# A change to a kernel

A Trainium2 kernel in raw Bass. Each change is traced through the code before it is run; then its result is given, and at the end why.

## The inputs

From the reference program:

~~~python
kernel_name = 'mk_gnn_ffn_d1_gnn_r64_74f551'
~~~

The reference program's inputs, by name, type and shape:

~~~text
x: float32 [50000, 256]
src: int32 [12500]
dst: int32 [12500]
L0_gnn_Wl1: float32 [256, 256]
L0_gnn_Wr1: float32 [256, 256]
L0_gnn_att1: float32 [4, 64]
L0_gnn_b1: float32 [256]
L0_gnn_Wl2: float32 [256, 256]
L0_gnn_Wr2: float32 [256, 256]
L0_gnn_att2: float32 [4, 64]
L0_gnn_b2: float32 [256]
L0_ffn_sW1: float32 [256, 256]
L0_ffn_sb1: float32 [256]
L0_ffn_sW2: float32 [256, 128]
L0_ffn_sb2: float32 [128]
L0_ffn_sW3: float32 [128, 256]
L0_ffn_sb3: float32 [256]
L0_ffn_eW1: float32 [4, 256, 128]
L0_ffn_eb1: float32 [4, 128]
L0_ffn_eW2: float32 [4, 128, 64]
L0_ffn_eb2: float32 [4, 64]
L0_ffn_eW3: float32 [4, 64, 256]
L0_ffn_eb3: float32 [4, 256]
L0_ffn_gW: float32 [256, 4]
L0_ffn_gb: float32 [4]
~~~

## The kernel

This version passes the check below. Parts that the changes do not touch are left out, as marked.

~~~python
from contextlib import ExitStack
import concourse.bass as bass
# ... lines 3 to 8 stand in the diff
P = 128
F = 256
KC = F // P
J = 4
G = P * J
H, C = 4, 64
SLOTS = 2
BIG = 1e30
LN_EPS = 1e-5
DEN_EPS = 1e-16
SLOPE = 0.2
NE = 4
# ... lines 21 to 25 left out
        self.nodes, self.edges = nodes, edges
        self.groups, self.tiles = -(-nodes // G), -(-edges // P)
def run(eng, pairs, steps):
    aheads = [ahead for _, ahead in steps]
    groups = 2 * pairs
    first = 1 - min(0, *aheads) // 2
    end = (groups - 1 - max(0, *aheads)) // 2
    def at(k, slot):
        for step, ahead in steps:
            step(k + (slot + ahead) // 2, (slot + ahead) % 2)
    def apart(g):
        for step, ahead in steps:
            if 0 <= g + ahead < groups:
                step((g + ahead) // 2, (g + ahead) % 2)
    for g in range(-max(aheads), 2 * first):
        apart(g)
    assert first < end
    with eng.Fori(first, end) as k:
        for slot in range(SLOTS):
            at(k, slot)
    for g in range(2 * end, groups - min(0, *aheads)):
        apart(g)
def done(g):
    return g + SLOTS
def start_counts(nc, semaphores, counts):
    with nc.Block() as block:
        @block.sync
        def _(sp):
            for semaphore in semaphores:
                sp.sem_clear(semaphore)
            for count in counts:
                sp.sem_inc(count, SLOTS - 1)
def wait_apart(eng, m, semaphore, value):
    eng.wait_ge(semaphore, value)
# ... lines 60 to 65 stand in the diff
    def sb(name, shape, dt=F32):
        return ctx.enter_context(nc.sbuf_tensor(name, shape, dt))
    nt = m.tiles
    m.ident = sb("ident", [P, P])
    m.minus_half = sb("minus_half", [P, 2 * J])
# ... lines 71 to 77 stand in the diff
    m.sw2 = sb("sw2", [P, KC, P])
    m.ew2 = sb("ew2", [P, NE, EH2])
# ... lines 80 to 83 left out
    m.gw = sb("gw", [P, KC, NE])
# ... lines 85 to 97 left out
    loaded = nc.alloc_semaphore("setup_loaded")
    idx_loaded = nc.alloc_semaphore("setup_idx_loaded")
    cleared = nc.alloc_semaphore("setup_cleared")
    m.passed = nc.alloc_semaphore("passed")
    ident_ready = nc.alloc_semaphore("setup_ident_ready")
    rows_ready = nc.alloc_semaphore("setup_rows_ready")
# ... lines 104 to 115 stand in the diff
        (m.sw2[:, :, :], a["L0_ffn_sW2"].rearrange("(c p) n -> p c n", p=P)),
        (m.ew2[:, :, :], a["L0_ffn_eW2"].rearrange("e p n -> p e n")),
        (m.sw3[:, :], a["L0_ffn_sW3"]),
        (m.b3[0:NE, :], a["L0_ffn_eb3"]),
        (m.b3[NE:NE + 1, :], a["L0_ffn_sb3"].partition_broadcast(1)),
        (m.gw[:, :, :], a["L0_ffn_gW"].rearrange("(c p) n -> p c n", p=P)),
        (m.gb[:, :], a["L0_ffn_gb"].partition_broadcast(P)),
# ... lines 123 to 126 left out
    for e in range(NE):
        plain.append((m.w1[:, :, (2 + e) * P:(3 + e) * P], a["L0_ffn_eW1"][e].rearrange("(c p) n -> p c n", p=P)))
# ... lines 129 to 134 stand in the diff
        (m.scr_rows[0:full, 1, :], dst[0:full * P].rearrange("(t p) -> t p", p=P)),
        (m.scr_rows[0:full, 2, :], dst[1:full * P + 1].rearrange("(t p) -> t p", p=P)),
        (m.scr_rows[full:full + 1, 0, 0:tail], src[full * P:m.edges].partition_broadcast(1)),
        (m.scr_rows[full:full + 1, 1, 0:tail], dst[full * P:m.edges].partition_broadcast(1)),
        (m.scr_rows[full:full + 1, 2, 0:tail - 1], dst[full * P + 1:m.edges].partition_broadcast(1)),
        (m.dst_row[:, 1:1 + m.edges], dst.partition_broadcast(P)),
    ]
    with nc.psum_tensor("ps_cols", [P, 3, nt], F32) as ps_cols, nc.Block() as block:
        @block.sync
        def _(sp):
# ... lines 145 to 154 stand in the diff
            pool.memset(m.last_row_ones[:, :], 0.0).then_inc(step, 1)
            pool.memset(m.tie[:, :, :], 1.0).then_inc(step, 1)
# ... lines 157 to 162 left out
            pool.affine_select(out=m.ident[:, :], in_=m.ident[:, :], compare_op=ALU.not_equal, fill=1.0, base=0,
                               pattern=[[-1, P]], channel_multiplier=1).then_inc(ident_ready, 1)
# ... lines 165 to 168 left out
            pool.wait_ge(step, 7)
        @block.vector
# ... lines 171 to 178 stand in the diff
            dve.tensor_copy(m.scr_cols[:, :, :], ps_cols[:, :, :]).then_inc(cols_ready, 1)
            dve.wait_ge(cols_ready, 2)
# ... lines 181 to 187 left out
            dve.scalar_tensor_tensor(out=m.put_col[:, :], in0=m.scr_a[:, :], scalar=float(m.nodes), in1=m.scr_cols[:, 1, :],
                                     op0=ALU.mult, op1=ALU.add).then_inc(cols_ready, 1)
            dve.tensor_scalar(m.carry_pen[:, :], m.carry_pen[:, :], -1.0, BIG, ALU.add, ALU.mult).then_inc(cols_ready, 1)
            dve.wait_ge(cols_ready, 9)
        @block.tensor
        def _(pe):
            pe.wait_ge(ident_ready, 1)
            pe.wait_ge(rows_ready, 2)
# ... lines 196 to 202 stand in the diff
    with ExitStack() as ctx:
        def sb(n, shape, dt=F32):
            return ctx.enter_context(nc.sbuf_tensor(name + n, shape, dt))
        semaphores = []
        def sem(n):
            semaphores.append(ctx.enter_context(nc.semaphore(name + n)))
            return semaphores[-1]
        x = sb("x", [P, SLOTS, J, F])
        side = sb("side", [P, SLOTS, J, F])
        stats = sb("stats", [P, SLOTS, J, 6])
        moments = sb("moments", [P, SLOTS, J, 2])
        var = sb("var", [P, SLOTS, J])
        rstd = sb("rstd", [P, SLOTS, J])
        xt = sb("xt", [P, SLOTS, KC, G])
# ... lines 217 to 219 left out
        ps_t = [ctx.enter_context(nc.psum_tensor(f"{name}ps_t{i}", [P, KC, G], F32)) for i in range(SLOTS)]
        ps_o = [ctx.enter_context(nc.psum_tensor(f"{name}ps_o{i}", [P, J, F], F32)) for i in range(SLOTS)]
# ... lines 222 to 227 stand in the diff
         xt_ready, product_ready, z_ready, low_ready, exp_ready, res_ready) = counts
        rows_of = side if norm else x
        start_counts(nc, semaphores, counts)
        with nc.Block() as block:
            @block.sync
            def _(sp):
                def load(k, slot):
                    g = 2 * k + slot
                    start = group_rows(m.nodes, g, m.groups)
                    sp.wait_ge(rows_ready if norm else turned, done(g - SLOTS))
                    sp.dma_start(x[:, slot, :, :], nodes_of(feed, start)).then_inc(x_loaded[slot], 16)
# ... lines 239 to 245 stand in the diff
                    g = 2 * k + slot
                    dve.wait_ge(x_loaded[slot], 16 * k + 16)
                    for j in range(J):
                        last = dve.bn_stats(stats[:, slot, j, :], x[:, slot, j, :])
                    last.then_inc(stats_ready, 1)
                    dve.wait_ge(rstd_ready, done(g - SLOTS))
                    wait_apart(dve, m, stats_ready, done(g))
                    for j in range(J):
                        last = dve.bn_aggr(moments[:, slot, j, :], stats[:, slot, j, :])
                    last.then_inc(moments_ready, 1)
                def normalise(k, slot):
# ... lines 257 to 262 stand in the diff
                    last.then_inc(rows_ready, 1)
                def biased(k, slot):
                    g = 2 * k + slot
                    bias = m.b_gat[layer][:, :].unsqueeze(1).broadcast_to([P, J, F])
                    dve.wait_ge(res_ready, done(g - SLOTS))
                    dve.wait_ge(product_ready, done(g))
                    dve.tensor_tensor(z[:, slot, :, :], ps_o[slot][:, :, :], bias, ALU.add).then_inc(z_ready, 1)
                def elu(k, slot):
# ... lines 271 to 273 left out
                    dve.scalar_tensor_tensor(out=res[:, slot, :, :], in0=ps_o[slot][:, :, :], scalar=-1.0,
                                             in1=z[:, slot, :, :], op0=ALU.add, op1=ALU.max).then_inc(res_ready, 1)
# ... lines 276 to 286 left out
            def _(pool):
                def scales(k, slot):
                    g = 2 * k + slot
                    pool.wait_ge(moments_ready, done(g))
                    pool.tensor_tensor(var[:, slot, :], moments[:, slot, :, 1], m.ln_eps[:, 0:J], ALU.add).then_inc(var_ready, 1)
                    pool.wait_ge(rows_ready, done(g - SLOTS))
                    pool.wait_ge(var_ready, done(g))
                    pool.tensor_tensor(rstd[:, slot, :], var[:, slot, :], m.minus_half[:, 0:J], ALU.pow).then_inc(rstd_ready, 1)
# ... lines 295 to 302 left out
            def _(pe):
                def turn(k, slot):
# ... lines 305 to 314 left out
                def product(k, slot):
# ... lines 316 to 323 left out
                run(pe, pairs, [(product, 0), (turn, 2)])
            @block.scalar
            def _(act):
                def evacuate(k, slot):
                    g = 2 * k + slot
                    act.wait_ge(turned, done(g))
                    act.wait_ge(product_ready, done(g - SLOTS))
                    act.activation(xt[:, slot, :, :], ps_t[slot][:, :, :], ACT.Copy).then_inc(xt_ready, 1)
# ... lines 332 to 338 stand in the diff
                    g = 2 * k + slot
                    act.wait_ge(exp_ready, done(g - SLOTS))
                    act.wait_ge(z_ready, done(g))
                    act.activation(low[:, slot, :, :], z[:, slot, :, :], ACT.Relu, scale=-1.0).then_inc(low_ready, 1)
                    act.wait_ge(low_ready, done(g))
                    act.activation(ps_o[slot][:, :, :], low[:, slot, :, :], ACT.Exp, scale=-1.0).then_inc(exp_ready, 1)
                if norm:
                    run(act, pairs, [(exps, 0), (evacuate, 3), (store, 0)])
                else:
                    run(act, pairs, [(evacuate, 2), (store, 0)])
                for slot in range(SLOTS):
                    act.wait_ge(stored[slot], 16 * pairs)
def attend_edges(nc, m, layer, feed, resid, out):
    pairs = m.tiles // 2
    name = f"e{layer}_"
    norm = layer == 0
    W = H * (C + 1)
    with ExitStack() as ctx:
        def sb(n, shape, dt=F32):
            return ctx.enter_context(nc.sbuf_tensor(name + n, shape, dt))
        def ps(n, shape):
            return ctx.enter_context(nc.psum_tensor(name + n, shape, F32))
        semaphores = []
        def sem(n):
            semaphores.append(ctx.enter_context(nc.semaphore(name + n)))
            return semaphores[-1]
        def heads(ap):
            return ap.unsqueeze(2).broadcast_to([ap.shape[0], H, C])
        src_idx = sb("src_idx", [P, SLOTS, 1], I32)
        dst_idx = sb("dst_idx", [P, SLOTS, 1], I32)
# ... lines 369 to 388 stand in the diff
        ex = sb("ex", [P, SLOTS, 4 * H])
        v = sb("v", [P, H, C + 1])
        carried = sb("carried", [P, H, C + 1])
        state = sb("state", [P, SLOTS, W + H])
# ... lines 393 to 396 left out
        both = sb("both", [P, F])
        z = sb("z", [P, SLOTS, F])
        low = sb("low", [P, SLOTS, F])
        res = sb("res", [P, SLOTS, F]) if norm else z
        ps_t = ps("ps_t", [P, 2, KC, P])
        ps_m = [ps(f"ps_m{i}", [P, 4, F]) for i in range(SLOTS)]
        ps_e = ps("ps_e", [P, 2 * F])
        ps_c = ps("ps_c", [P, W + H])
# ... lines 405 to 412 stand in the diff
        init = sem("init")
        def size(t):
            return m.edges - t * P if isinstance(t, int) and t == m.tiles - 1 else P
        start_counts(nc, semaphores, s.values())
        with nc.Block() as block:
            @block.gpsimd
            def _(pool):
# ... lines 420 to 426 stand in the diff
                    for i, idx in ((0, src_idx), (1, dst_idx)):
# ... lines 428 to 441 stand in the diff
                    wait_apart(pool, m, s["z"], done(t - SLOTS))
                    pool.tensor_copy(res_idx[:, slot, :], m.dst_col[:, bass.ds(t, 1)]).then_inc(s["resid_idx"], 1)
                    wait_apart(pool, m, s["resid_idx"], done(t))
                    pool.indirect_dma_start(out=resid_rows[0:p, slot, :], out_offset=None, in_=resid[:, :],
                                            in_offset=bass.IndirectOffsetOnAxis(ap=res_idx[0:p, slot, :], axis=0)
                                            ).then_inc(gathered[2][slot], 16)
                def combine(k, slot):
                    t = 2 * k + slot
                    p = size(t)
                    pool.wait_ge(s["coef"], done(t))
                    sums = state[0:p, slot, 0:W].rearrange("p (h c) -> p h c", h=H)[:, :, 0:C]
# ... lines 453 to 456 left out
                    pool.tensor_tensor(both[0:p, :], sum_part[0:p, :], loop_part[0:p, slot, :], ALU.add).then_inc(s["both"], 1)
# ... lines 458 to 465 left out
                    else:
                        pool.tensor_tensor(low[0:p, slot, :], both[0:p, :], m.b_gat[layer][0:p, :], ALU.add).then_inc(s["zb"], 1)
                        pool.wait_ge(gathered[2][slot], 16 * k + 16)
                        pool.wait_ge(s["zb"], done(t))
                        pool.tensor_tensor(target, low[0:p, slot, :], resid_rows[0:p, slot, :], ALU.add).then_inc(s["z"], 1)
                def scatter(k, slot):
                    t = 2 * k + slot
                    p = size(t)
                    wait_apart(pool, m, scattered[slot], 16 * k)
                    pool.tensor_copy(put_idx[:, slot, :], m.put_col[:, bass.ds(t, 1)]).then_inc(s["put"], 1)
                    pool.wait_ge(s["res"] if norm else s["z"], done(t))
                    wait_apart(pool, m, s["put"], done(t))
                    pool.indirect_dma_start(out=out[:, :], out_offset=bass.IndirectOffsetOnAxis(ap=put_idx[0:p, slot, :], axis=0),
# ... lines 479 to 513 stand in the diff
                    top = state[0:p, slot, W:W + H]
                    dve.wait_ge(s["carry"], done(t))
                    dve.wait_ge(s["tile_max"], done(t))
                    pen_t = m.carry_pen[0:p, bass.ds(t, 1)]
                    dve.scalar_tensor_tensor(out=top, in0=ps_c[0:p, W:W + H], scalar=pen_t, in1=tile_max[0:p, slot, :],
                                             op0=ALU.add, op1=ALU.max).then_inc(s["max"], 1)
                    dve.wait_ge(s["ex"], done(t - 1))
                    dve.wait_ge(s["max"], done(t))
                    dve.tensor_tensor(loop_max[0:p, :], top, logits[0:p, slot, H:2 * H], ALU.max).then_inc(s["arg0"], 1)
# ... lines 523 to 529 left out
                def pre_activations(k, slot):
                    t = 2 * k + slot
                    p = size(t)
                    dve.wait_ge(s["tile_max"], done(t - 1))
                    dve.wait_ge(s["left"], done(t))
                    right = ps_m[slot][0:p, 3, :].unsqueeze(1).broadcast_to([p, 2, F])
                    dve.tensor_tensor(ps_e[0:p, :].rearrange("p (i f) -> p i f", i=2), left[0:p, slot, :, :], right,
                                      ALU.add).then_inc(s["pre"], 1)
                def weigh(k, slot):
                    t = 2 * k + slot
                    p = size(t)
                    dve.wait_ge(s["sums"], done(t - 1))
                    dve.wait_ge(s["ex"], done(t))
                    dve.tensor_tensor(v[0:p, :, 0:C], ps_m[slot][0:p, 1, :].rearrange("p (h c) -> p h c", h=H),
                                      heads(ex[0:p, slot, 0:H]), ALU.mult)
                    dve.tensor_copy(v[0:p, :, C], ex[0:p, slot, 0:H]).then_inc(s["v"], 1)
                    dve.wait_ge(s["state"], done(t - 1))
# ... lines 547 to 574 stand in the diff
                    dve.wait_ge(s["coef"], done(t - 1))
                    dve.tensor_tensor(den[0:p, 0, :], dens, a, ALU.mult).then_inc(s["den0"], 1)
                    dve.wait_ge(s["den0"], done(t))
                    dve.scalar_tensor_tensor(out=den[0:p, 1, :], in0=den[0:p, 0, :], scalar=DEN_EPS, in1=b,
                                             op0=ALU.add, op1=ALU.add).then_inc(s["den1"], 1)
# ... lines 580 to 582 left out
                    dve.tensor_tensor(coef[0:p, slot, 0:H], a, den[0:p, 0, :], ALU.mult)
                    dve.tensor_tensor(coef[0:p, slot, H:2 * H], b, den[0:p, 0, :], ALU.mult).then_inc(s["coef"], 1)
                    dve.wait_ge(s["coef"], done(t))
                    dve.tensor_tensor(loop_part[0:p, slot, :].rearrange("p (h c) -> p h c", h=H),
                                      ps_m[slot][0:p, 2, :].rearrange("p (h c) -> p h c", h=H),
                                      heads(coef[0:p, slot, H:2 * H]), ALU.mult).then_inc(s["loop_part"], 1)
                def group(k, slot):
                    t = 2 * k + slot
                    p = size(t)
# ... lines 592 to 606 stand in the diff
                    dve.wait_ge(s["res"], done(t - SLOTS))
                    dve.wait_ge(s["z"], done(t))
                    dve.tensor_scalar(low[0:p, slot, :], z[0:p, slot, :], 0.0, None, ALU.min).then_inc(s["low"], 1)
                def elu(k, slot):
                    t = 2 * k + slot
                    p = size(t)
                    dve.wait_ge(scattered[slot], 16 * k)
                    dve.wait_ge(s["exp"], done(t))
# ... lines 615 to 625 stand in the diff
                    t = 2 * k + slot
                    pe.wait_ge(init, 1)
                    pe.wait_ge(s["carried"], done(t - 1))
                    pe.wait_ge(s["state"], done(t - 1))
                    pe.matmul(ps_c[:, :], lhsT=m.last_row_ones[:, :], rhs=state[:, 1 - slot, :], start=True,
                              stop=True).then_inc(s["carry"], 1)
                def turn(k, slot):
# ... lines 633 to 646 stand in the diff
                    p = size(t)
                    pe.wait_ge(s["loop_part"], done(t - SLOTS))
                    pe.wait_ge(s["xt"], done(t))
                    for i, (first, last_) in enumerate(((1, 2), (2, 4))):
                        for c in range(KC):
# ... lines 652 to 673 stand in the diff
                    t = 2 * k + slot
                    p = size(t)
# ... lines 676 to 687 stand in the diff
                    act.wait_ge(s["product"], done(t - SLOTS))
                    act.wait_ge(s["turned"], done(t))
                    act.activation(xt[:, slot, :, :, 0:p], ps_t[:, :, :, 0:p], ACT.Copy).then_inc(s["xt"], 1)
                def evacuate_left(k, slot):
                    t = 2 * k + slot
                    p = size(t)
                    act.wait_ge(s["pre"], done(t - SLOTS))
                    act.wait_ge(s["product"], done(t))
                    act.activation(left[0:p, slot, :, :], ps_m[slot][0:p, 1:3, :], ACT.Copy).then_inc(s["left"], 1)
                def low_exp(k, slot):
                    t = 2 * k + slot
# ... lines 699 to 705 stand in the diff
    with ExitStack() as ctx:
        def sb(n, shape, dt=F32):
            return ctx.enter_context(nc.sbuf_tensor(name + n, shape, dt))
        semaphores = []
        def sem(n):
            semaphores.append(ctx.enter_context(nc.semaphore(name + n)))
            return semaphores[-1]
        x = sb("x", [P, SLOTS, J, F])
        again = sb("again", [P, SLOTS, J, F])
        rows = sb("rows", [P, SLOTS, J, F])
        stats = sb("stats", [P, SLOTS, J, 6])
        moments = sb("moments", [P, SLOTS, J, 2])
        var = sb("var", [P, SLOTS, J])
        rstd = sb("rstd", [P, SLOTS, J])
        xt = sb("xt", [P, SLOTS, KC, G])
# ... lines 721 to 724 left out
        logits = sb("logits", [P, J, NE])
# ... lines 726 to 738 left out
        bank = [ctx.enter_context(nc.psum_tensor(f"{name}bank{i}", [P, G], F32)) for i in range(5)]
# ... lines 740 to 744 left out
        s = {n: sem(n) for n in ("stats", "moments", "var", "rstd", "rows", "gate_product", "logits", "top", "shifted",
                                      "exps", "total", "inverse", "gates", "compared", "tied", "beaten", "rank", "chosen", "over",
                                      "exps2", "picked", "total2", "inverse2", "weight", "spread0", "spread1", "gate_rows",
                                      "gate_t", "gated0", "gated1", "y", "res")}
        turned, xt_kept = sem("turned"), sem("xt_kept")
# ... lines 750 to 755 left out
        with nc.Block() as block:
            @block.sync
            def _(sp):
                def load(k, slot):
                    g = 2 * k + slot
                    sp.wait_ge(s["rows"], done(g - SLOTS))
                    sp.dma_start(x[:, slot, :, :], nodes_of(feed, group_rows(m.nodes, g, m.groups))).then_inc(x_loaded[slot], 16)
                def load_again(k, slot):
                    g = 2 * k + slot
                    sp.wait_ge(s["res"], done(g - SLOTS))
                    sp.dma_start(again[:, slot, :, :], nodes_of(feed, group_rows(m.nodes, g, m.groups))).then_inc(again_loaded[slot], 16)
# ... lines 767 to 773 stand in the diff
                for slot in range(SLOTS):
                    sp.wait_ge(stored[slot], 16 * pairs)
            @block.gpsimd
            def _(pool):
                def scales(k, slot):
                    g = 2 * k + slot
                    pool.wait_ge(s["moments"], done(g))
                    pool.tensor_tensor(var[:, slot, :], moments[:, slot, :, 1], m.ln_eps[:, 0:J], ALU.add).then_inc(s["var"], 1)
                    pool.wait_ge(s["rows"], done(g - SLOTS))
                    pool.wait_ge(s["var"], done(g))
                    pool.tensor_tensor(rstd[:, slot, :], var[:, slot, :], m.minus_half[:, 0:J], ALU.pow).then_inc(s["rstd"], 1)
                run(pool, pairs, [(scales, 0)])
            @block.vector
            def _(dve):
                def statistics(k, slot):
                    g = 2 * k + slot
                    dve.wait_ge(x_loaded[slot], 16 * k + 16)
                    for j in range(J):
                        last = dve.bn_stats(stats[:, slot, j, :], x[:, slot, j, :])
                    last.then_inc(s["stats"], 1)
                    dve.wait_ge(s["rstd"], done(g - SLOTS))
                    wait_apart(dve, m, s["stats"], done(g))
                    for j in range(J):
                        last = dve.bn_aggr(moments[:, slot, j, :], stats[:, slot, j, :])
                    last.then_inc(s["moments"], 1)
                def normalise(k, slot):
                    g = 2 * k + slot
                    dve.wait_ge(turned, KC * g)
                    dve.wait_ge(s["rstd"], done(g))
                    for j in range(J):
                        last = dve.tensor_scalar(rows[:, slot, j, :], x[:, slot, j, :], moments[:, slot, j, 0:1],
                                                 rstd[:, slot, j:j + 1], ALU.subtract, ALU.mult)
                    last.then_inc(s["rows"], 1)
# ... lines 807 to 838 left out
                def weights(k, slot):
# ... lines 840 to 868 left out
            def _(pe):
# ... lines 870 to 909 left out
                def turn(k, slot):
                    g = 2 * k + slot
                    pe.wait_ge(s["rows"], done(g))
                    for c in range(KC):
# ... lines 914 to 917 left out
                        last.then_inc(turned, 1)
                def turn_gates(k, slot):
# ... lines 920 to 922 left out
                    for j in range(J):
                        last = pe.transpose(bank[0][0:NE + 1, j * P:(j + 1) * P], weight[:, j, :], m.ident[:, :])
                    last.then_inc(s["gate_rows"], 1)
# ... lines 926 to 932 stand in the diff
                    pe.wait_ge(s["gate_t"], done(g))
                    for q in range(2):
                        pe.matmul(bank[1 + q][:, :], lhsT=m.over_features[:, q, :], rhs=gate_t[:, :], start=True,
# ... lines 936 to 949 stand in the diff
            def _(act):
# ... lines 951 to 985 left out
                run(act, pairs, [(keep_first_a, 0), (exp_logits, 0), (keep_first_b, 0), (exp_gates, 0), (keep_first_c, 0),
# ... lines 987 to 991 left out
def gat_ffn_program(nc, inputs, out):
    a = inputs
# ... lines 994 to 1005 stand in the diff
    import concourse.bacc as bacc
# ... lines 1007 to 1018 left out
~~~

## The check

Each version is built for the chip and then run in the instruction-level simulator with its race detector on. The run must end, and the outputs must be finite and agree with the reference within bounds. A version can fail by a data race, a semaphore race, a deadlock, NaN or inf, wrong values, a read of memory that it has not written, or a refusal by the build. The simulator fills memory that was never written with NaN and refuses most reads of bytes that still belong to an earlier tile.

## Change 1, to the kernel above

~~~diff
--- before.py
+++ after.py
@@ -3,6 +3,7 @@
 from concourse import mybir
 F32 = mybir.dt.float32
 I32 = mybir.dt.int32
+BF16 = mybir.dt.bfloat16
 ALU = mybir.AluOpType
 ACT = mybir.ActivationFunctionType
 AXX = mybir.AxisListType.X
@@ -60,6 +61,8 @@
     eng.sem_inc(m.passed, 1)
 def group_rows(n, g, groups):
     return n - G if isinstance(g, int) and g == groups - 1 else g * G
+def last_group(m, g):
+    return isinstance(g, int) and g == m.groups - 1
 def nodes_of(dram, start):
     return dram[bass.ds(start, G), :].rearrange("(p j) f -> p j f", j=J)
 def setup(nc, m, a, ctx):
@@ -71,7 +74,8 @@
     m.ln_eps = sb("ln_eps", [P, 2 * J])
     m.last_row_ones = sb("last_row_ones", [P, P])
     m.w_gat = [sb(f"w_gat{i}", [P, KC, 2 * F]) for i in range(2)]
-    m.att = [sb(f"att{i}", [P, F]) for i in range(2)]
+    m.att_cols = [sb(f"att_cols{i}", [P, KC, H]) for i in range(2)]
+    m.ident_b = sb("ident_b", [P, P], BF16)
     m.b_gat = [sb(f"b_gat{i}", [P, F]) for i in range(2)]
     m.w1 = sb("w1", [P, KC, NC1 * P])
     m.b1 = sb("b1", [P, NC1])
@@ -104,12 +108,12 @@
     cols_ready = nc.alloc_semaphore("setup_cols_ready")
     step = nc.alloc_semaphore("setup_step")
     full, tail = m.edges // P, m.edges % P
+    onto_zeros = []
     plain = [
         (m.w_gat[i][:, :, s * F:(s + 1) * F], w.rearrange("(c p) n -> p c n", p=P))
         for i in range(2) for s, w in enumerate((a[f"L0_gnn_Wl{i + 1}"], a[f"L0_gnn_Wr{i + 1}"]))
     ]
     for i in range(2):
-        plain.append((m.att[i][:, :], a[f"L0_gnn_att{i + 1}"].rearrange("h c -> (h c)").partition_broadcast(P)))
         plain.append((m.b_gat[i][:, :], a[f"L0_gnn_b{i + 1}"].partition_broadcast(P)))
     plain += [
         (m.w1[:, :, 0:2 * P], a["L0_ffn_sW1"].rearrange("(c p) n -> p c n", p=P)),
@@ -129,6 +133,10 @@
         half = slice((e % 2) * EH2, (e % 2 + 1) * EH2)
         plain.append((m.ew3[half, e // 2, :], a["L0_ffn_eW3"][e]))
         plain.append((m.b2[half, 1 + e // 2:2 + e // 2], a["L0_ffn_eb2"][e:e + 1, :].rearrange("e p -> p e")))
+    for h in range(H):
+        part = slice(h % 2 * C, (h % 2 + 1) * C)
+        for i in range(2):
+            onto_zeros.append((m.att_cols[i][part, h // 2, h:h + 1], a[f"L0_gnn_att{i + 1}"][h:h + 1, :].rearrange("h c -> c h")))
     src, dst = a["src"], a["dst"]
     indexes = [
         (m.scr_rows[0:full, 0, :], src[0:full * P].rearrange("(t p) -> t p", p=P)),
@@ -145,10 +153,13 @@
             with nc.allow_non_contiguous_dma(reason="bias columns, once"):
                 for out, in_ in plain:
                     sp.dma_start(out, in_).then_inc(loaded, 16)
-            sp.wait_ge(cleared, 2)
+            sp.wait_ge(cleared, 4)
             for out, in_ in indexes:
                 sp.dma_start(out, in_).then_inc(idx_loaded, 16)
-            sp.wait_ge(loaded, 16 * len(plain))
+            with nc.allow_non_contiguous_dma(reason="attention vectors as columns, once"):
+                for out, in_ in onto_zeros:
+                    sp.dma_start(out, in_).then_inc(loaded, 16)
+            sp.wait_ge(loaded, 16 * (len(plain) + len(onto_zeros)))
         @block.gpsimd
         def _(pool):
             pool.memset(m.ident[:, :], 0.0).then_inc(step, 1)
@@ -171,8 +182,12 @@
         def _(dve):
             dve.memset(m.scr_rows[:, :, :], -1).then_inc(cleared, 1)
             dve.memset(m.dst_row[:, :], -1).then_inc(cleared, 1)
+            for i in range(2):
+                dve.memset(m.att_cols[i][:, :, :], 0.0).then_inc(cleared, 1)
             dve.memset(m.ln_eps[:, :], LN_EPS)
             dve.memset(m.minus_half[:, :], -0.5).then_inc(rows_ready, 1)
+            dve.wait_ge(ident_ready, 1)
+            dve.tensor_copy(m.ident_b[:, :], m.ident[:, :])
             dve.wait_ge(idx_loaded, 16 * len(indexes))
             dve.tensor_copy(m.scr_rowsf[:, :, :], m.scr_rows[:, :, :]).then_inc(rows_ready, 1)
             dve.wait_ge(cols_ready, 1)
@@ -196,7 +211,7 @@
             for i in range(3):
                 last = pe.transpose(ps_cols[:, i, :], m.scr_rowsf[:, i, :], m.ident[0:nt, 0:nt])
             last.then_inc(cols_ready, 1)
-def dense(nc, m, layer, feed, resid, out):
+def dense(nc, m, layer, feed, resid, out, rows_out):
     pairs = m.groups // 2
     name = f"d{layer}_"
     norm = layer == 0
@@ -222,6 +237,7 @@
         x_loaded = [sem(f"x_loaded{i}") for i in range(SLOTS)]
         r_loaded = [sem(f"r_loaded{i}") for i in range(SLOTS)]
         stored = [sem(f"stored{i}") for i in range(SLOTS)]
+        rows_stored = [sem(f"rows_stored{i}") for i in range(SLOTS)]
         counts = [sem(n) for n in ("stats_ready", "moments_ready", "var_ready", "rstd_ready", "rows_ready", "turned",
                                    "xt_ready", "product_ready", "z_ready", "low_ready", "exp_ready", "res_ready")]
         (stats_ready, moments_ready, var_ready, rstd_ready, rows_ready, turned,
@@ -239,7 +255,18 @@
                     if not norm:
                         sp.wait_ge(z_ready, done(g - SLOTS))
                         sp.dma_start(side[:, slot, :, :], nodes_of(resid, start)).then_inc(r_loaded[slot], 16)
-                run(sp, pairs, [(load, 0)])
+                def store_rows(k, slot):
+                    g = 2 * k + slot
+                    sp.wait_ge(rows_ready, done(g))
+                    if last_group(m, g):
+                        sp.wait_ge(rows_stored[0], 16 * pairs)
+                    sp.dma_start(nodes_of(rows_out, group_rows(m.nodes, g, m.groups)), side[:, slot, :, :]).then_inc(rows_stored[slot], 16)
+                if norm:
+                    run(sp, pairs, [(load, 2), (store_rows, 0)])
+                    for slot in range(SLOTS):
+                        sp.wait_ge(rows_stored[slot], 16 * pairs)
+                else:
+                    run(sp, pairs, [(load, 0)])
             @block.vector
             def _(dve):
                 def statistics(k, slot):
@@ -257,6 +284,7 @@
                     g = 2 * k + slot
                     dve.wait_ge(rstd_ready, done(g))
                     dve.wait_ge(turned, done(g - SLOTS))
+                    dve.wait_ge(rows_stored[slot], 16 * k)
                     for j in range(J):
                         last = dve.tensor_scalar(side[:, slot, j, :], x[:, slot, j, :], moments[:, slot, j, 0:1],
                                                  rstd[:, slot, j:j + 1], ALU.subtract, ALU.mult)
@@ -332,7 +360,7 @@
                 def store(k, slot):
                     g = 2 * k + slot
                     act.wait_ge(res_ready, done(g))
-                    if isinstance(g, int) and g == m.groups - 1:
+                    if last_group(m, g):
                         act.wait_ge(stored[0], 16 * pairs)
                     act.dma_start(nodes_of(out, group_rows(m.nodes, g, m.groups)), res[:, slot, :, :]).then_inc(stored[slot], 16)
                 def exps(k, slot):
@@ -369,20 +397,15 @@
         res_idx = sb("res_idx", [P, SLOTS, 1], I32)
         put_idx = sb("put_idx", [P, SLOTS, 1], I32)
         x = sb("x", [P, SLOTS, 2, F])
-        rows = sb("rows", [P, SLOTS, 2, F]) if norm else x
         resid_rows = sb("resid_rows", [P, SLOTS, F])
-        stats = sb("stats", [P, SLOTS, 2, 6])
-        moments = sb("moments", [P, SLOTS, 2, 2])
-        var = sb("var", [P, SLOTS, 2])
-        rstd = sb("rstd", [P, SLOTS, 2])
         xt = sb("xt", [P, SLOTS, 2, KC, P])
         left = sb("left", [P, SLOTS, 2, F])
         fifth = sb("fifth", [P, 2 * F])
-        scored = sb("scored", [P, 2, F])
+        leaky = sb("leaky", [P, 2, KC, P])
+        leaky_t = sb("leaky_t", [P, 2, KC, P])
         logits = sb("logits", [P, SLOTS, 2 * H])
         same = sb("same", [P, SLOTS, P])
-        pen = sb("pen", [P, P])
-        masked = sb("masked", [P, H, P])
+        pen = sb("pen", [P, SLOTS, P], BF16)
         tile_max = sb("tile_max", [P, SLOTS, H])
         loop_max = sb("loop_max", [P, H])
         arg = sb("arg", [P, 4 * H])
@@ -405,8 +428,8 @@
         ps_n = ps("ps_n", [P, W])
         gathered = [[sem(f"gathered_{w}{i}") for i in range(SLOTS)] for w in ("src", "dst", "resid")]
         scattered = [sem(f"scattered{i}") for i in range(SLOTS)]
-        names = ("idx", "stats", "moments", "var", "rstd", "rows", "turned", "xt", "product", "left", "pre", "prelu", "leaky",
-                 "scored", "logits", "spread", "same", "pen", "masked", "tile_max", "carry", "max", "arg0", "arg", "ex",
+        names = ("idx", "turned", "xt", "product", "left", "pre", "fifth", "leaky",
+                 "leaky_turned", "leaky_t", "logit_product", "logits", "spread", "same", "pen", "tile_max", "carry", "max", "arg0", "arg", "ex",
                  "v", "carried", "sums", "state", "den0", "den1", "den2", "coef", "loop_part", "sum_part", "both", "z",
                  "low", "exp", "res", "put", "resid_idx", "zb")
         s = {n: sem(n) for n in names}
@@ -420,7 +443,7 @@
                 def gather(k, slot):
                     t = 2 * k + slot
                     p = size(t)
-                    wait_apart(pool, m, s["rows"] if norm else s["turned"], done(t - SLOTS))
+                    wait_apart(pool, m, s["turned"], done(t - SLOTS))
                     pool.tensor_copy(src_idx[:, slot, :], m.src_col[:, bass.ds(t, 1)])
                     pool.tensor_copy(dst_idx[:, slot, :], m.dst_col[:, bass.ds(t, 1)]).then_inc(s["idx"], 1)
                     wait_apart(pool, m, s["idx"], done(t))
@@ -428,14 +451,6 @@
                         pool.indirect_dma_start(out=x[0:p, slot, i, :], out_offset=None, in_=feed[:, :],
                                                 in_offset=bass.IndirectOffsetOnAxis(ap=idx[0:p, slot, :], axis=0)
                                                 ).then_inc(gathered[i][slot], 16)
-                def scales(k, slot):
-                    t = 2 * k + slot
-                    p = size(t)
-                    pool.wait_ge(s["moments"], done(t))
-                    pool.tensor_tensor(var[0:p, slot, :], moments[0:p, slot, :, 1], m.ln_eps[0:p, 0:2], ALU.add).then_inc(s["var"], 1)
-                    pool.wait_ge(s["rows"], done(t - SLOTS))
-                    pool.wait_ge(s["var"], done(t))
-                    pool.tensor_tensor(rstd[0:p, slot, :], var[0:p, slot, :], m.minus_half[0:p, 0:2], ALU.pow).then_inc(s["rstd"], 1)
                 def gather_resid(k, slot):
                     t = 2 * k + slot
                     p = size(t)
@@ -479,35 +494,13 @@
                                             in_=res[0:p, slot, :], in_offset=None, bounds_check=m.nodes - 1,
                                             oob_is_err=False).then_inc(scattered[slot], 16)
                 if norm:
-                    run(pool, pairs, [(gather, 4), (scatter, -2), (combine, 0), (scales, 3)])
+                    run(pool, pairs, [(gather, 3), (scatter, -2), (combine, 0)])
                 else:
                     run(pool, pairs, [(gather, 3), (scatter, -1), (gather_resid, 0), (combine, 0)])
                 for slot in range(SLOTS):
                     pool.wait_ge(scattered[slot], 16 * pairs)
             @block.vector
             def _(dve):
-                def statistics(k, slot):
-                    t = 2 * k + slot
-                    p = size(t)
-                    for i in range(2):
-                        dve.wait_ge(gathered[i][slot], 16 * k + 16)
-                    for i in range(2):
-                        last = dve.bn_stats(stats[0:p, slot, i, :], x[0:p, slot, i, :])
-                    last.then_inc(s["stats"], 1)
-                    dve.wait_ge(s["rstd"], done(t - SLOTS))
-                    wait_apart(dve, m, s["stats"], done(t))
-                    for i in range(2):
-                        last = dve.bn_aggr(moments[0:p, slot, i, :], stats[0:p, slot, i, :])
-                    last.then_inc(s["moments"], 1)
-                def normalise(k, slot):
-                    t = 2 * k + slot
-                    p = size(t)
-                    dve.wait_ge(s["turned"], done(t - SLOTS))
-                    dve.wait_ge(s["rstd"], done(t))
-                    for i in range(2):
-                        last = dve.tensor_scalar(rows[0:p, slot, i, :], x[0:p, slot, i, :], moments[0:p, slot, i, 0:1],
-                                                 rstd[0:p, slot, i:i + 1], ALU.subtract, ALU.mult)
-                    last.then_inc(s["rows"], 1)
                 def maxima(k, slot):
                     t = 2 * k + slot
                     p = size(t)
@@ -547,28 +540,30 @@
                     dve.tensor_tensor(carried[0:p, :, :], ps_c[0:p, 0:W].rearrange("p (h c) -> p h c", h=H),
                                       ex[0:p, slot, H:2 * H].unsqueeze(2).broadcast_to([p, H, C + 1]), ALU.mult
                                       ).then_inc(s["carried"], 1)
-                def score(k, slot):
-                    t = 2 * k + slot
-                    p = size(t)
-                    att = m.att[layer][0:p, :].unsqueeze(1).broadcast_to([p, 2, F])
-                    dve.wait_ge(s["logits"], done(t - 1))
-                    dve.wait_ge(s["prelu"], done(t))
-                    dve.tensor_tensor(ps_e[0:p, :], ps_e[0:p, :], fifth[0:p, :], ALU.max).then_inc(s["leaky"], 1)
-                    dve.wait_ge(s["leaky"], done(t))
-                    dve.tensor_tensor(scored[0:p, :, :], ps_e[0:p, :].rearrange("p (i f) -> p i f", i=2), att,
-                                      ALU.mult).then_inc(s["scored"], 1)
+                def leaky_rows(k, slot):
+                    t = 2 * k + slot
+                    p = size(t)
+                    dve.wait_ge(s["leaky_turned"], done(t - 1))
+                    dve.wait_ge(s["fifth"], done(t))
+                    dve.tensor_tensor(leaky[0:p, :, :, :].rearrange("p i c f -> p (i c f)"), ps_e[0:p, :], fifth[0:p, :],
+                                      ALU.max).then_inc(s["leaky"], 1)
+                def keep_logits(k, slot):
+                    t = 2 * k + slot
+                    p = size(t)
                     dve.wait_ge(s["arg"], done(t - SLOTS))
-                    dve.wait_ge(s["scored"], done(t))
-                    dve.reduce_sum(logits[0:p, slot, :], scored[0:p, :, :].rearrange("p i (h c) -> p (i h) c", h=H),
-                                   axis=AXX).then_inc(s["logits"], 1)
+                    dve.wait_ge(s["logit_product"], done(t))
+                    dve.tensor_copy(logits[0:p, slot, :], ps_e[0:p, 0:2 * H]).then_inc(s["logits"], 1)
                 def accumulate(k, slot):
                     t = 2 * k + slot
                     p = size(t)
                     dve.wait_ge(s["both"], done(t - SLOTS))
                     dve.wait_ge(s["carried"], done(t))
                     dve.wait_ge(s["sums"], done(t))
-                    dve.tensor_tensor(state[0:p, slot, 0:W], ps_n[0:p, :], carried[0:p, :, :].rearrange("p h c -> p (h c)"),
+                    dve.tensor_tensor(state[0:p, slot, 0:W], ps_n[0:p, 0:W], carried[0:p, :, :].rearrange("p h c -> p (h c)"),
                                       ALU.add).then_inc(s["state"], 1)
+                def coefficients(k, slot):
+                    t = 2 * k + slot
+                    p = size(t)
                     dve.wait_ge(s["state"], done(t))
                     a, b = ex[0:p, slot, 2 * H:3 * H], ex[0:p, slot, 3 * H:4 * H]
                     dens = state[0:p, slot, 0:W].rearrange("p (h c) -> p h c", h=H)[:, :, C]
@@ -592,15 +587,16 @@
                     dve.wait_ge(s["sums"], done(t - SLOTS))
                     dve.tensor_scalar(same[0:p, slot, 0:p], m.dst_row[0:p, bass.ds(t * P + 1, p)], m.dst_colf[0:p, bass.ds(t, 1)],
                                       None, ALU.is_equal).then_inc(s["same"], 1)
-                    dve.wait_ge(s["masked"], done(t - 1))
+                    dve.wait_ge(s["spread"], done(t - SLOTS))
                     dve.wait_ge(s["same"], done(t))
-                    dve.tensor_scalar(pen[0:p, 0:p], same[0:p, slot, 0:p], -1.0, BIG, ALU.add, ALU.mult).then_inc(s["pen"], 1)
+                    dve.tensor_scalar(pen[0:p, slot, 0:p], same[0:p, slot, 0:p], -1.0, BIG, ALU.add, ALU.mult).then_inc(s["pen"], 1)
+                def group_maxima(k, slot):
+                    t = 2 * k + slot
+                    p = size(t)
+                    dve.wait_ge(s["max"], done(t - SLOTS))
                     dve.wait_ge(s["spread"], done(t))
-                    dve.wait_ge(s["pen"], done(t))
-                    dve.tensor_tensor(masked[0:p, :, 0:p], ps_e[0:p, :].rearrange("p (h e) -> p h e", h=H)[:, :, 0:p],
-                                      pen[0:p, 0:p].unsqueeze(1).broadcast_to([p, H, p]), ALU.add).then_inc(s["masked"], 1)
-                    dve.wait_ge(s["masked"], done(t))
-                    dve.reduce_max(tile_max[0:p, slot, :], masked[0:p, :, 0:p], axis=AXX).then_inc(s["tile_max"], 1)
+                    dve.reduce_max(tile_max[0:p, slot, :], ps_e[0:p, :].rearrange("p (h e) -> p h e", h=H)[:, :, 0:p],
+                                   axis=AXX).then_inc(s["tile_max"], 1)
                 def low_part(k, slot):
                     t = 2 * k + slot
                     p = size(t)
@@ -615,11 +611,8 @@
                     dve.scalar_tensor_tensor(out=res[0:p, slot, :], in0=low[0:p, slot, :], scalar=-1.0, in1=z[0:p, slot, :],
                                              op0=ALU.add, op1=ALU.max).then_inc(s["res"], 1)
                 dve.memset(state[:, SLOTS - 1, :], 0.0).then_inc(init, 1)
-                if norm:
-                    run(dve, pairs, [(maxima, 0), (normalise, 2), (pre_activations, 1), (weigh, 0), (score, 1), (accumulate, 0),
-                                     (group, 1), (low_part, -1), (statistics, 3), (elu, -1)])
-                else:
-                    run(dve, pairs, [(maxima, 0), (pre_activations, 1), (weigh, 0), (score, 1), (accumulate, 0), (group, 1)])
+                run(dve, pairs, [(maxima, 0), (pre_activations, 1), (weigh, 0), (leaky_rows, 1), (accumulate, 0), (keep_logits, 1),
+                                 (coefficients, 0), (group, 2), (group_maxima, 1)] + [(low_part, -1), (elu, -1)] * norm)
             @block.tensor
             def _(pe):
                 def carry(k, slot):
@@ -633,14 +626,11 @@
                     t = 2 * k + slot
                     p = size(t)
                     pe.wait_ge(s["xt"], done(t - 1))
-                    if norm:
-                        pe.wait_ge(s["rows"], done(t))
-                    else:
-                        for i in range(2):
-                            pe.wait_ge(gathered[i][slot], 16 * k + 16)
+                    for i in range(2):
+                        pe.wait_ge(gathered[i][slot], 16 * k + 16)
                     for i in range(2):
                         for c in range(KC):
-                            last = pe.transpose(ps_t[:, i, c, 0:p], rows[0:p, slot, i, c * P:(c + 1) * P], m.ident[0:p, 0:p])
+                            last = pe.transpose(ps_t[:, i, c, 0:p], x[0:p, slot, i, c * P:(c + 1) * P], m.ident[0:p, 0:p])
                     last.then_inc(s["turned"], 1)
                 def product(k, slot):
                     t = 2 * k + slot
@@ -652,22 +642,44 @@
                             last = pe.matmul(ps_m[slot][0:p, first:last_, :], lhsT=xt[:, slot, i, c, 0:p],
                                              rhs=m.w_gat[layer][:, c, 0:(last_ - first) * F], start=c == 0, stop=c == KC - 1)
                     last.then_inc(s["product"], 1)
+                def turn_leaky(k, slot):
+                    t = 2 * k + slot
+                    p = size(t)
+                    pe.wait_ge(s["leaky"], done(t))
+                    for i in range(2):
+                        for c in range(KC):
+                            last = pe.transpose(ps_e[:, (i * KC + c) * P:(i * KC + c) * P + p], leaky[0:p, i, c, :], m.ident[0:p, 0:p])
+                    last.then_inc(s["leaky_turned"], 1)
+                def score(k, slot):
+                    t = 2 * k + slot
+                    p = size(t)
+                    pe.wait_ge(s["leaky_t"], done(t))
+                    for i in range(2):
+                        for c in range(KC):
+                            last = pe.matmul(ps_e[0:p, i * H:(i + 1) * H], lhsT=leaky_t[:, i, c, 0:p],
+                                             rhs=m.att_cols[layer][:, c, :], start=c == 0, stop=c == KC - 1)
+                    last.then_inc(s["logit_product"], 1)
                 def spread(k, slot):
                     t = 2 * k + slot
                     p = size(t)
+                    pe.wait_ge(s["pen"], done(t))
                     pe.wait_ge(s["logits"], done(t))
+                    along = ps_e[0:p, :].rearrange("p (h e) -> p h e", h=H)[:, :, 0:p]
+                    pe.matmul(along, lhsT=m.ident_b[0:p, 0:p], rhs=pen[0:p, slot, 0:p].unsqueeze(1).broadcast_to([p, H, p]),
+                              start=True, stop=False, skip_group_check=True)
                     for h in range(H):
-                        last = pe.matmul(ps_e[0:p, h * P:h * P + p], lhsT=logits[0:p, slot, h:h + 1].broadcast_to([p, p]),
-                                         rhs=m.ident[0:p, 0:p], start=True, stop=True)
+                        att = m.att_cols[layer][:, h // 2, h:h + 1].broadcast_to([P, p])
+                        last = pe.matmul(ps_e[0:p, h * P:h * P + p], lhsT=att, rhs=leaky_t[:, 0, h // 2, 0:p],
+                                         start=False, stop=h == H - 1, skip_group_check=True)
                     last.then_inc(s["spread"], 1)
                 def sums(k, slot):
                     t = 2 * k + slot
                     p = size(t)
                     pe.wait_ge(s["state"], done(t - 1))
                     pe.wait_ge(s["v"], done(t))
-                    pe.matmul(ps_n[0:p, :], lhsT=same[0:p, slot, 0:p], rhs=v[0:p, :, :].rearrange("p h c -> p (h c)"),
+                    pe.matmul(ps_n[0:p, 0:W], lhsT=same[0:p, slot, 0:p], rhs=v[0:p, :, :].rearrange("p h c -> p (h c)"),
                               start=True, stop=True).then_inc(s["sums"], 1)
-                run(pe, pairs, [(carry, 0), (turn, 2), (sums, 0), (spread, 1), (product, 2)])
+                run(pe, pairs, [(turn_leaky, 1), (sums, 0), (score, 1), (turn, 2), (spread, 1), (carry, 1), (product, 2)])
             @block.scalar
             def _(act):
                 def weights(k, slot):
@@ -676,12 +688,19 @@
                     act.wait_ge(s["coef"], done(t - SLOTS))
                     act.wait_ge(s["arg"], done(t))
                     act.activation(ex[0:p, slot, :], arg[0:p, :], ACT.Exp).then_inc(s["ex"], 1)
-                def leaky(k, slot):
-                    t = 2 * k + slot
-                    p = size(t)
+                def fifths(k, slot):
+                    t = 2 * k + slot
+                    p = size(t)
+                    act.wait_ge(s["leaky"], done(t - 1))
                     act.wait_ge(s["pre"], done(t))
-                    act.wait_ge(s["scored"], done(t - 1))
-                    act.activation(fifth[0:p, :], ps_e[0:p, :], ACT.Copy, scale=SLOPE).then_inc(s["prelu"], 1)
+                    act.activation(fifth[0:p, :], ps_e[0:p, :], ACT.Copy, scale=SLOPE).then_inc(s["fifth"], 1)
+                def evacuate_leaky(k, slot):
+                    t = 2 * k + slot
+                    p = size(t)
+                    act.wait_ge(s["spread"], done(t - 1))
+                    act.wait_ge(s["leaky_turned"], done(t))
+                    act.activation(leaky_t[:, :, :, 0:p], ps_e[:, :].rearrange("f (i c e) -> f i c e", i=2, c=KC)[:, :, :, 0:p],
+                                   ACT.Copy).then_inc(s["leaky_t"], 1)
                 def evacuate_rows(k, slot):
                     t = 2 * k + slot
                     p = size(t)
@@ -699,7 +718,7 @@
                     p = size(t)
                     act.wait_ge(s["low"], done(t))
                     act.activation(low[0:p, slot, :], low[0:p, slot, :], ACT.Exp).then_inc(s["exp"], 1)
-                run(act, pairs, [(weights, 0), (leaky, 1), (evacuate_rows, 2)] + [(low_exp, -1)] * norm + [(evacuate_left, 2)])
+                run(act, pairs, [(weights, 0), (evacuate_left, 1), (fifths, 1), (evacuate_leaky, 1), (evacuate_rows, 2)] + [(low_exp, -1)] * norm)
 def ffn(nc, m, feed, out):
     pairs = m.groups // 2
     name = "f_"
@@ -767,7 +786,7 @@
                 def store(k, slot):
                     g = 2 * k + slot
                     sp.wait_ge(s["res"], done(g))
-                    if isinstance(g, int) and g == m.groups - 1:
+                    if last_group(m, g):
                         sp.wait_ge(stored[0], 16 * pairs)
                     sp.dma_start(nodes_of(out, group_rows(m.nodes, g, m.groups)), res[:, slot, :, :]).then_inc(stored[slot], 16)
                 run(sp, pairs, [(load, 3), (load_again, 0), (store, -1)])
@@ -926,7 +945,7 @@
                 def second_layer(k, slot):
                     g = 2 * k + slot
                     pe.wait_ge(kept1, NC1 * (g + 1))
-                    pe.wait_ge(xt_kept, KC * g + KC + 1 if not last_group(g) else KC * (g + 1))
+                    pe.wait_ge(xt_kept, KC * g + KC + 1 if not last_group(m, g) else KC * (g + 1))
                     for c in range(KC):
                         last = pe.matmul(bank[3][:, :], lhsT=m.sw2[:, c, :], rhs=act1[:, c, :], start=c == 0, stop=c == KC - 1)
                     last.then_inc(made2, 1)
@@ -936,14 +955,12 @@
                                   stop=True).then_inc((s["spread0"], s["spread1"])[q], 1)
                     for q in range(2):
                         if q == 0:
-                            pe.wait_ge(xt_kept, KC * (g + 2) if not last_group(g) else KC * (g + 1))
+                            pe.wait_ge(xt_kept, KC * (g + 2) if not last_group(m, g) else KC * (g + 1))
                         for i in range(2):
                             e = 2 * q + i
                             last = pe.matmul(bank[4 if q == 0 else 0][i * EH2:(i + 1) * EH2, :], lhsT=m.ew2[:, e, :],
                                              rhs=act1[:, 2 + e, :], start=True, stop=True)
                         last.then_inc(made2, 1)
-                def last_group(g):
-                    return isinstance(g, int) and g == m.groups - 1
                 run(pe, pairs, [(gate_product, 0), (first_layer_start, 0), (third_layer, -1), (first_layer_end, 0), (turn, 1),
                                 (turn_gates, 0), (second_layer, 0)])
             @block.scalar
@@ -994,12 +1011,13 @@
     nodes, edges = a["x"].shape[0], a["src"].shape[0]
     m = Shared(nodes, edges)
     h1 = nc.dram_tensor("hidden", (nodes, F), F32, kind="Internal").ap()
+    normed = nc.dram_tensor("normed", (nodes, F), F32, kind="Internal").ap()
     x1 = nc.dram_tensor("attended", (nodes, F), F32, kind="Internal").ap()
     with ExitStack() as ctx:
         setup(nc, m, a, ctx)
-        dense(nc, m, 0, a["x"], None, h1)
-        attend_edges(nc, m, 0, a["x"], None, h1)
-        dense(nc, m, 1, h1, a["x"], x1)
+        dense(nc, m, 0, a["x"], None, h1, normed)
+        attend_edges(nc, m, 0, normed, None, h1)
+        dense(nc, m, 1, h1, a["x"], x1, None)
         attend_edges(nc, m, 1, h1, a["x"], x1)
         ffn(nc, m, x1, out)
 def kernel(**inputs):
~~~

### Trace

**Step 1. Hunks in order.**
- `BF16` and a module-level `last_group(m, g)` are added.
- Setup drops `m.att`. It adds `att_cols` [P,2,4] per layer and bf16 `ident_b`. `onto_zeros` holds eight small DMAs, `cleared` goes from 2 to 4, and the `loaded` total grows.
- `dense` gains `rows_out`, `rows_stored`, `store_rows`, SP load ahead 2, and a wait in `normalise`.
- `attend_edges` loses its normalisation and gathers `normed`. `leaky`, `leaky_t` and slotted bf16 `pen` are new; `scored` and `masked` go.
- DVE gets `leaky_rows`, `keep_logits`, `coefficients` and `group_maxima`. PE gets `turn_leaky`, `score` and a new `spread`; `carry` moves to ahead 1. ACT gets `fifths` and `evacuate_leaky`; `evacuate_left` moves to ahead 1. All `run` lists change.
- `ffn` passes `m` to `last_group`. The driver adds DRAM `normed`.

**Step 2. Setup.** Can a column DMA land before its memset? DVE increments `cleared` four times, at `scr_rows`, `dst_row` and the two `att_cols`, and SP holds at `wait_ge(cleared, 4)`. For h=3, part is 64:128 and the entry is `[64:128, 1, 3:4]`, fed by a [64,1] view. Feature 64·3+c equals 128+64+c, so the chunk and partition agree. `loaded` is read only at its full total in the printed code. `ident_b` is copied after `ident_ready`, and Pool's increment there depends on nothing from DVE. Later DVE instructions with increments follow it, before the block ends.

**Step 3. Rows stored by dense 0.** `normalise(k)` writes `side[slot]` after `turned` and `rows_stored[slot] >= 16*k`. For g=0 the value is 0. For g=2, k=1, it is 16, which is store 0 complete. Store k is issued after `rows_ready`, itself behind that wait, so one semaphore never has two stores in flight. The last group starts at n−G and overlaps only group groups−2, in slot 0; `wait_ge(rows_stored[0], 16 * pairs)` orders the two DRAM writes. SP ends on both semaphores, so `normed` is complete for layer 0's gathers.

Could the SP order block? Load(g+2) waits for `rows_ready` done(g), as does store(g), and normalise(g+2) needs exactly those two. No cycle forms. Normalise reads only x, moments and rstd, so gathering normalised rows gives the same values.

**Step 4. Life of `ps_e`, one bank (512 fp32).** The suspicion is that two engines meet in it. The chain for tile t is:
- DVE `pre`, after `tile_max` done(t−1).
- ACT `fifths`, after `pre`.
- DVE `leaky_rows`, after `fifth`.
- PE `turn_leaky`, after `leaky`.
- ACT `evacuate_leaky`, after `leaky_turned`.
- PE `score`, after `leaky_t`.
- DVE `keep_logits`, after `logit_product`.
- PE `spread`, after `logits`.
- DVE `group_maxima`, after `spread`.

Every link is a semaphore on the engine instruction, so no pair overlaps, in this tile or the next.

**Step 5. Single buffers.** `fifth` is rewritten after `leaky` done(t−1), its reader. `leaky` is rewritten after `leaky_turned` done(t−1). `leaky_t` is rewritten after `spread` done(t−1), the last of its readers, since `score` precedes it on PE. `pen[slot]` waits for `spread` done(t−2). `same[slot]` waits for `sums` done(t−2), and the PE passed the wait for that tile's `pen` in `spread` before that `sums`. `logits[slot]` waits for `arg` done(t−2); its last read inside `maxima` stands in lines left out.

**Step 6. Spread arithmetic.** The bf16 matmul gives out[m,(h,e)] = pen[m,e], with N = 4·128 = 512 at most. Both operands are bf16. With `start=True` it clears the bank's bits and sets them on the columns h·128..h·128+p−1. The Trainium skill's page on PSUM says a matmul without the first flag adds where the bit is set. Each fp32 matmul then addresses exactly such columns. Head h adds the sum over f of att[f,h]·leaky_t[f,e], with zeros outside its half, which is the logit of edge e. Masked entries are about −1e30 rounded to bf16, harmless under a maximum; entries of the group add 0 exactly. With p below 128 the addressed columns are still written. Whether the builder takes `skip_group_check` is not shown.

**Step 7. Score.** It writes columns 0:4, then 4:8. The second `start` clears bits of the first group, but that group has finished and only bits are cleared, not data. `keep_logits` reads columns 0:8, matching the old (i h) order.

**Step 8. Operands.** `leaky_rows` has one PSUM and one SBUF input, as does `accumulate`. `turn_leaky` writes [128,p] fp32, and the ACT read covers just 0:p of each 128-column part. `pen` bf16 goes to SBUF. PSUM banks: ps_t 1, ps_m 4, ps_e 1, ps_c 1, ps_n 1, eight in all. SBUF in `attend_edges` shrinks.

**Step 9. Early `carry`.** Carry(t+1) runs in PE trip t, after `carried` done(t) and `state` done(t). Does it overwrite `ps_c` under a reader? Maxima(t) read it before `weigh(t)`, whose last read increments `carried`. It reads `state[:, slot of t]`, including the top that `maxima(t)` wrote earlier on DVE. Maxima(t+2) rewrites that slot only after `carry` done(t+2). Carry(0) waits for `init` and reads the memset slot 1. No carry follows the short last tile.

**Step 10. Deadlock, middle trip g.** Maxima(g) needs carry(g) from PE trip g−1 and tile_max(g) from DVE g−1. ACT then gives ex(g) and left(g+1), the latter needing product(g+1), PE g−1. DVE does pre(g+1); ACT does fifth(g+1); DVE does weigh(g) and leaky(g+1); PE does turn_leaky(g+1) and sums(g); DVE accumulates. ACT gives leaky_t(g+1), after spread(g); PE scores; DVE keeps the logits. PE turn(g+2) needs xt(g+1), ACT g−1, and gather(g+2), Pool g−1, which waits for turned(g). Spread(g+1) needs pen(g+1), from group in DVE g−1, and logits(g+1). Group_maxima(g+1) follows. Product(g+2) needs loop_part(g) from `coefficients(g)`, and xt(g+2) from ACT trip g. Scatter(g−2) needs res(g−2), DVE g−1; elu(g−1) needs scatter(g−3), Pool g−1. No backward edge appears.

**Step 11. Ends.** At DVE g=−2 only group(0) runs, with its waits at 0. At g=−1 pre(0), leaky(0), logits(0), group(1) and maxima of group 0 run; PE did turn(0) and product(0) at −2. Counters begin at 1, so done(−1)=1 passes. With ahead 2 the loop's highest t is groups−3, and with Pool's ahead 3 it is groups−2, so the short tile is always a Python integer. At the tail, `apart` drops steps past groups−1, and nobody waits on dropped ones.

**Step 12. ps_m and x.** `evacuate_left(g+1)` is later than before; product(g+3) waits for loop_part(g+1), which follows left(g+1) through `pre`. x[slot] is regathered after `turned` done(t−2), its only reader now. The removed `rows` and `prelu` waits have no printed users left. In `ffn`, calls to `last_group` in left-out lines are not visible; the printed calls carry `m`.

**Step 13. Weighing.** No fault was met. The riskiest access is the mixed-dtype accumulation in `spread` over `ps_e`; it is closed by `pe.wait_ge(s["logits"], done(t))` and by the start matmul covering every column. The remaining doubt lies in builder checks on that matmul. The forecast is a pass.

Verdict before the run: it passes the check (chance of passing: 85 in 100).

### Result

The version passed the check.

## Why change 1 passed

A near version failed with a data race:

~~~text
PsumBankConflict: PSUM bank conflict (core 0): DVE READ(e0_ps_n) and the earlier PE WRITE(e0_ps_n) both use PSUM bank 7, partitions 0-31, and nothing orders them: the earlier instruction is PE instruction #1619 and engine DVE is only synchronized with PE instructions through #1610.
Prior Instruction I-2074 :  PE Matmult out=[dt.float32@e0_ps_n_set+264:[[268, 128], [1, 4]]] in=[dt.float32@att_cols0_set+4:[[8, 128], [1, 4]], dt.float32@e0_leaky_t_set+384:[[512, 128], [1, 128]]] start_tensor_calc=False stop_tensor_calc=True tile_size=(128, 128) tile_position=(0, 0)  update:S[e0_logit_product]++1
[cut]
~~~

From that version to this one (the hunks that bear on the fault; 4 others are left out):

~~~diff
--- before.py
+++ after.py
@@ -426,5 +426,5 @@
         ps_e = ps("ps_e", [P, 2 * F])
         ps_c = ps("ps_c", [P, W + H])
-        ps_n = ps("ps_n", [P, W + 2 * H])
+        ps_n = ps("ps_n", [P, W])
         gathered = [[sem(f"gathered_{w}{i}") for i in range(SLOTS)] for w in ("src", "dst", "resid")]
         scattered = [sem(f"scattered{i}") for i in range(SLOTS)]
@@ -553,5 +553,5 @@
                     dve.wait_ge(s["arg"], done(t - SLOTS))
                     dve.wait_ge(s["logit_product"], done(t))
-                    dve.tensor_copy(logits[0:p, slot, :], ps_n[0:p, W:W + 2 * H]).then_inc(s["logits"], 1)
+                    dve.tensor_copy(logits[0:p, slot, :], ps_e[0:p, 0:2 * H]).then_inc(s["logits"], 1)
                 def accumulate(k, slot):
                     t = 2 * k + slot
@@ -651,20 +654,23 @@
                     t = 2 * k + slot
                     p = size(t)
-                    att = m.att_cols[layer]
+                    pe.wait_ge(s["leaky_t"], done(t))
+                    for i in range(2):
+                        for c in range(KC):
+                            last = pe.matmul(ps_e[0:p, i * H:(i + 1) * H], lhsT=leaky_t[:, i, c, 0:p],
+                                             rhs=m.att_cols[layer][:, c, :], start=c == 0, stop=c == KC - 1)
+                    last.then_inc(s["logit_product"], 1)
+                def spread(k, slot):
+                    t = 2 * k + slot
+                    p = size(t)
                     pe.wait_ge(s["pen"], done(t))
-                    pe.wait_ge(s["leaky_t"], done(t))
+                    pe.wait_ge(s["logits"], done(t))
                     along = ps_e[0:p, :].rearrange("p (h e) -> p h e", h=H)[:, :, 0:p]
                     pe.matmul(along, lhsT=m.ident_b[0:p, 0:p], rhs=pen[0:p, slot, 0:p].unsqueeze(1).broadcast_to([p, H, p]),
                               start=True, stop=False, skip_group_check=True)
                     for h in range(H):
-                        last = pe.matmul(ps_e[0:p, h * P:h * P + p], lhsT=att[:, h // 2, h:h + 1].broadcast_to([P, p]),
-                                         rhs=leaky_t[:, 0, h // 2, 0:p], start=False, stop=h == H - 1, skip_group_check=True)
+                        att = m.att_cols[layer][:, h // 2, h:h + 1].broadcast_to([P, p])
+                        last = pe.matmul(ps_e[0:p, h * P:h * P + p], lhsT=att, rhs=leaky_t[:, 0, h // 2, 0:p],
+                                         start=False, stop=h == H - 1, skip_group_check=True)
                     last.then_inc(s["spread"], 1)
-                    pe.wait_ge(s["logits"], done(t - 1))
-                    for i in range(2):
-                        for c in range(KC):
-                            last = pe.matmul(ps_n[0:p, W + i * H:W + (i + 1) * H], lhsT=leaky_t[:, i, c, 0:p], rhs=att[:, c, :],
-                                             start=c == 0, stop=c == KC - 1)
-                    last.then_inc(s["logit_product"], 1)
                 def sums(k, slot):
                     t = 2 * k + slot
~~~

The bank most easily broken is `ps_n`. `accumulate` reads it on DVE once `dve.wait_ge(s["sums"], done(t))` passes, while PE continues straight from `sums` to `score` for the next tile.

In the near version `score` also wrote `ps_n[0:p, W + i * H:W + (i + 1) * H]`. Its waits there were `pen` done(t), `leaky_t` done(t) and, just before those matmuls, `logits` done(t-1); none of them waits for the `state` increment of `accumulate`. The message names the write by `e0_ps_n_set+264` (W = 260, plus H = 4) and `e0_logit_product`. DVE was ordered only through PE #1610, and the write is #1619. Counting one bias matmul, four head matmuls and four score matmuls gives nine, so #1610 is likely `sums` and the DVE read likely `accumulate`; the printed text does not name the read.

The columns are disjoint, but the message and the Trainium skill's PSUM page both judge by bank and partitions, and the page counts a different address in the same bank and quadrant as a collision.

Here `score` writes `ps_e[0:p, i * H:(i + 1) * H]`. `ps_n` has one writer, `sums`, held by `pe.wait_ge(s["state"], done(t - 1))` until the last reader finishes. The logits in `ps_e` are guarded by `logit_product` before the DVE copy and by `pe.wait_ge(s["logits"], done(t))` before `spread` overwrites them.

On a chip. No chip run of this version is shown, and a pass in the simulator leaves that open.

The trace in hindsight. The forecast was right. Step 4 decided it, with the full semaphore chain over `ps_e`. The risk that broke the near version was barely touched: step 8 counts `ps_n` as one bank, but no step follows `sums`, `accumulate` and `state` through it.

Step 3 is false in "normalise(g+2) needs exactly those two": it also waits for `rstd_ready` done(g+2) and `turned` done(g). No cycle follows from them. Step 1 is false in "All `run` lists change": the Pool list for layer 1 in `attend_edges` stays `[(gather, 3), (scatter, -1), (gather_resid, 0), (combine, 0)]`. Step 11 is loose in "with its waits at 0": `group(0)` also waits for `same` done(0), which is 2 and is met by its own increment.

Step 2 rested partly on left-out Pool lines, step 5 on the left-out `arg` read. The pass settles that the build accepts `skip_group_check` and the bf16 start followed by fp32 accumulation.

To carry over. When a small matmul result moves into or out of a PSUM tensor, list every reader and writer of that bank on each engine and find the wait between each pair on two different engines in the same quadrant, even where columns are disjoint.
